# A change to a kernel

A Trainium2 kernel in raw Bass. Each change is traced through the code before it is run; then its result is given, and at the end why.

## The inputs

From the reference program:

~~~python
kernel_name = 'mk_metaformer_d1_conv_nchw256_r4_a75ec5'
_drawn_inputs = setup_inputs
def setup_inputs(seed: int=0):
    np.random.seed(seed)
    _w = jnp.asarray
    def _rec_inputs():
        import jax
        import jax.numpy as jnp
        _gk = jax.random.key(seed)
        x = 7.22e-05 + 1 * jax.random.normal(jax.random.fold_in(_gk, 1), (8, 64, 16, 16), jnp.float32)
        return x
    x = _rec_inputs()
    def _L0_conv_setup():
        import jax, jax.numpy as jnp
        import numpy as np
        key = jax.random.key(seed)
        ks = jax.random.split(key, 7)
        B, C, H, W = (8, 64, 16, 16)
        Ck, Cv, Co = (32, 32, 64)
        s = lambda fan_in: 1.0 / np.sqrt(fan_in)
        return {'x': jax.random.normal(ks[0], (B, C, H, W), dtype=jnp.float32), 'w_kq': jax.random.normal(ks[1], (Ck, C), dtype=jnp.float32) * s(C), 'b_kq': jax.random.normal(ks[2], (Ck,), dtype=jnp.float32) * s(C), 'w_v': jax.random.normal(ks[3], (Cv, C), dtype=jnp.float32) * s(C), 'b_v': jax.random.normal(ks[4], (Cv,), dtype=jnp.float32) * s(C), 'w_o': jax.random.normal(ks[5], (Co, Cv), dtype=jnp.float32) * s(Cv), 'b_o': jax.random.normal(ks[6], (Co,), dtype=jnp.float32) * s(Cv)}
    _L0_conv_all = _L0_conv_setup()
    _L0_conv_in = {k: v for k, v in _L0_conv_all.items() if k in ('w_kq', 'b_kq', 'w_v', 'b_v', 'w_o', 'b_o')}
    del _L0_conv_all
    def _L0_ffn_setup():
        import jax, jax.numpy as jnp
        import numpy as np
        N_EXPERTS = 8
        TOP_K = 2
        key = jax.random.key(seed)
        ks = jax.random.split(key, 5)
        B, T, C, E, H = (8, 512, 64, 8, 682)
        scale = 1.0 / np.sqrt(C)
        return {'x': jax.random.normal(ks[0], (B, T, C), dtype=jnp.float32), 'router_w': jax.random.normal(ks[1], (E, C), dtype=jnp.float32) * scale, 'w1': jax.random.normal(ks[2], (E, H, C), dtype=jnp.float32) * scale, 'w2': jax.random.normal(ks[3], (E, C, H), dtype=jnp.float32) * (1.0 / np.sqrt(H)), 'w3': jax.random.normal(ks[4], (E, H, C), dtype=jnp.float32) * scale}
    _L0_ffn_all = _L0_ffn_setup()
    _L0_ffn_in = {k: v for k, v in _L0_ffn_all.items() if k in ('router_w', 'w1', 'w2', 'w3')}
    del _L0_ffn_all
    return {'x': x, 'L0_conv_w_kq': _L0_conv_in['w_kq'], 'L0_conv_b_kq': _L0_conv_in['b_kq'], 'L0_conv_w_v': _L0_conv_in['w_v'], 'L0_conv_b_v': _L0_conv_in['b_v'], 'L0_conv_w_o': _L0_conv_in['w_o'], 'L0_conv_b_o': _L0_conv_in['b_o'], 'L0_ffn_router_w': _L0_ffn_in['router_w'], 'L0_ffn_w1': _L0_ffn_in['w1'], 'L0_ffn_w2': _L0_ffn_in['w2'], 'L0_ffn_w3': _L0_ffn_in['w3']}
def setup_inputs(seed=0):
    import zlib
    import numpy as np
    out = dict(_drawn_inputs(seed))
    spreads = {}
    factors = {'L0_conv_b_kq': 4.796}
    for name, (base, spread) in spreads.items():
        noise = np.random.default_rng([zlib.crc32(name.encode()), seed]).standard_normal(out[name].shape)
        drawn = base * np.exp(spread * noise) if base else spread * noise
        out[name] = jnp.asarray(drawn.astype(out[name].dtype))
    for name, factor in factors.items():
        out[name] = (out[name] * factor).astype(out[name].dtype)
    return out
~~~

## The kernel

This version passes the check below. Parts that the changes do not touch are left out, as marked.

~~~python
from contextlib import ExitStack
import concourse.bass as bass
from concourse import mybir
F32 = mybir.dt.float32
F32R = mybir.dt.float32r
BF16 = mybir.dt.bfloat16
I32 = mybir.dt.int32
U32 = mybir.dt.uint32
ALU = mybir.AluOpType
ACT = mybir.ActivationFunctionType
AX = mybir.AxisListType
B, C, N = 8, 64, 256
CK = 32
E, H = 8, 682
K_TOP = 2
P = 128
TILES = B * N // P
BLK = 512
NBLK = B * N // BLK
TPB = BLK // P
BPB = BLK // N
EPS = (1e-6, 1e-5)
SLOT = 256
HALVES = SLOT // P
CAP = B * N
NX = (K_TOP * CAP - 1) // SLOT
NT = E + NX
RW = C + 2
ID, GATE = C, C + 1
CHUNKS = -(-H // P)
HP = CHUNKS * P
WW = HP + CHUNKS * C
STEPS = CHUNKS // 2
PARK = K_TOP * CAP
YROWS = PARK + NT * SLOT
WSLOTS = 8
RING = 4
def metaformer(nc, x_tok, projections, value_output, b_o, experts, xs, ys, out):
    with ExitStack() as ctx:
        def sb(name, shape, dt=F32):
            return ctx.enter_context(nc.sbuf_tensor(name, shape, dt))
        def sem(name):
            return ctx.enter_context(nc.semaphore(name))
        bank = [ctx.enter_context(nc.psum_tensor(f"bank{i}", [P, BLK], F32)) for i in range(8)]
        ident = sb("ident", [P, P])
        neg_half = sb("neg_half", [P, TILES])
        ones_row = sb("ones_row", [1, P])
        before = sb("before", [P, P], BF16)
        ones = sb("ones", [P, P], BF16)
        order = sb("order", [P, E])
        base = sb("base", [P, E])
        steps256 = sb("steps256", [P, STEPS + 4])
# ... lines 53 to 63 left out
        x_sb = sb("x_sb", [P, TILES, C])
        x_bias = sb("x_bias", [P, TILES, C])
        t_sb = sb("t_sb", [P, TILES, C])
        xn = sb("xn", [P, TILES, 2, C])
        rows = sb("rows", [P, TILES, K_TOP, RW])
        parts = sb("parts", [P, 2, TILES, 6])
        moments = sb("moments", [P, 2, TILES, 2])
        variance = sb("variance", [P, 2, TILES])
        rstd = sb("rstd", [P, 2, TILES])
        x_hi = sb("x_hi", [P, NBLK, BLK], F32R)
        x_lo = sb("x_lo", [P, NBLK, BLK], F32R)
        t_cols = sb("t_cols", [C, 2, BLK])
        u_sb = sb("u_sb", [P, TILES, C + 1])
        neg_max = sb("neg_max", [P, B, 2])
        bias = sb("bias", [P, C])
        inv_sum = sb("inv_sum", [P, B, 2])
# ... lines 80 to 122 left out
        bk, bv = proj[:, CK + E:], vo[:, 3 * C:]
        x_loaded = [sem("x_loaded_first"), sem("x_loaded_rest")]
        consts_loaded = sem("consts_loaded")
        consts_made, ident_zeroed = sem("consts_made"), sem("ident_zeroed")
        ones_made, tables_made = sem("ones_made"), sem("tables_made")
        dve_step = sem("dve_step")
        dve_consts = sem("dve_consts")
        moments_ready = sem("moments_ready")
        variance_ready = sem("variance_ready")
        rstd_ready = sem("rstd_ready")
        xn_ready = sem("xn_ready")
        xT_done, x_hi_ready, x_lo_ready = sem("xT_done"), sem("x_hi_ready"), sem("x_lo_ready")
        kq_done, kq_hi_ready, kq_lo_ready = sem("kq_done"), sem("kq_hi_ready"), sem("kq_lo_ready")
        kq_stacked = [sem("kq_stacked_act"), sem("kq_stacked_dve")]
        u_done, u_copied = sem("u_done"), sem("u_copied")
        wu_done, bias_done, bias_added = sem("wu_done"), sem("bias_done"), sem("bias_added")
        bias_copied = sem("bias_copied")
# ... lines 140 to 149 left out
        t_cols_ready = sem("t_cols_ready")
        logits_done, logits_read = sem("logits_done"), sem("logits_read")
        taken_ready, carry_ready = sem("taken_ready"), sem("carry_ready")
        rank_done, rank_read = sem("rank_done"), sem("rank_read")
# ... lines 154 to 171 left out
        S_BANK, PT_BANK, O_BANK, U_BANK = bank[0:2], bank[2:4], bank[4], bank[5]
        T_BANK, K_BANK = bank[6], bank[7]
        H1_BANK, H3_BANK, Y_BANK, F_BANK = bank[0:3], bank[3:6], bank[6], bank[7]
        CONST_DMAS = 3
        PER_TILE = 16 * HALVES
        def tiles(k):
            return slice(TPB * k, TPB * (k + 1))
        block = ctx.enter_context(nc.Block())
        @block.sync
        def _(sp):
            own = (tiles(0), slice(TPB, TILES))
            sp.dma_start(x_sb[:, own[0], :], x_tok[:, own[0], :]).then_inc(x_loaded[0], 16)
            sp.dma_start(proj[:], projections).then_inc(consts_loaded, 16)
            sp.dma_start(vo[:], value_output).then_inc(consts_loaded, 16)
            sp.dma_start(bo[:], b_o).then_inc(consts_loaded, 16)
            sp.dma_start(x_sb[:, own[1], :], x_tok[:, own[1], :]).then_inc(x_loaded[1], 16)
            sp.wait_ge(zeros_made, 1)
            for q in range(NBLK):
                sp.dma_start(xs[E * CAP // NBLK * q:E * CAP // NBLK * (q + 1), :].rearrange("(p r) c -> p (r c)", p=P),
                             zeros[:]).then_inc(xs_cleared, 16)
            for e in range(E):
                sp.dma_start(weights[:, e, :], experts[e]).then_inc(w_loaded[e], 16)
            sp.wait_ge(dispatched, 16 * TILES * K_TOP)
            for i in range(E):
                sp.dma_start(x_in[:, i, :, :],
                             xs[CAP * i:CAP * i + SLOT, :].rearrange("(p h) c -> p h c", h=HALVES)
                             ).then_inc(x_in_loaded[i], 16)
            sp.wait_ge(table_ready, 1)
            for i in range(E, NT):
                s = i % WSLOTS
                e = sp.value_load(table[0:1, 0, i - E:i - E + 1], min_val=0, max_val=E - 1)
                r = sp.value_load(table[0:1, 1, i - E:i - E + 1], min_val=0, max_val=E * CAP - SLOT)
                sp.wait_ge(gated, i - WSLOTS + 1)
                sp.dma_start(x_in[:, s, :, :],
                             xs[bass.ds(r, SLOT), :].rearrange("(p h) c -> p h c", h=HALVES)
                             ).then_inc(x_in_loaded[s], 16)
                sp.wait_ge(hid_used, STEPS * (i - WSLOTS + 1))
                sp.dma_start(weights[:, s, :], experts[bass.ds(e, 1)].rearrange("o p c -> p (o c)")
                             ).then_inc(w_loaded[s], 16)
            for r in range(RING):
                sp.wait_ge(y_scattered[r], PER_TILE * len(range(r, NT, RING)))
            by_token = ys[0:PARK, :].rearrange("(p t k) c -> p t k c", t=TILES, k=K_TOP)
            for q in range(NBLK):
                sp.dma_start(y_in[:, tiles(q), :, :], by_token[:, tiles(q), :, :]).then_inc(y_loaded[q], 16)
            for q in range(NBLK):
                sp.wait_ge(result_ready, q + 1)
                for h in range(2):
                    sp.dma_start(out[:, BPB * q:BPB * (q + 1), P * h:P * (h + 1)],
                                 result[C * h:C * (h + 1), BPB * q:BPB * (q + 1), :]).then_inc(stored, 16)
            sp.wait_ge(stored, 16 * 2 * NBLK)
        @block.gpsimd
        def _(pool):
            nc.gpsimd.memset(ident[:], 0.0).then_inc(ident_zeroed, 1)
            nc.gpsimd.memset(neg_half[:], -0.5).then_inc(consts_made, 1)
            nc.gpsimd.memset(zeros[:], 0.0).then_inc(zeros_made, 1)
            pool.wait_ge(ident_zeroed, 1)
            nc.gpsimd.affine_select(out=ident[:], in_=ident[:], compare_op=ALU.not_equal, fill=1.0, base=0,
                                    pattern=[[-1, P]], channel_multiplier=1).then_inc(consts_made, 1)
            def inverse_deviation(norm, k):
                pool.wait_ge(moments_ready, NBLK * norm + k + 1)
                nc.gpsimd.tensor_scalar(variance[:, norm, tiles(k)], moments[:, norm, tiles(k), 1], EPS[norm], None,
                                        ALU.add).then_inc(variance_ready, 1)
                pool.wait_ge(variance_ready, NBLK * norm + k + 1)
                nc.gpsimd.tensor_tensor(rstd[:, norm, tiles(k)], variance[:, norm, tiles(k)], neg_half[:, tiles(k)],
                                        ALU.pow).then_inc(rstd_ready, 1)
            def count_up(dst, pattern, start, per_partition):
                nc.gpsimd.iota(dst, pattern=pattern, base=start, channel_multiplier=per_partition,
                               allow_small_or_imprecise_dtypes=True).then_inc(tables_made, 1)
            def scatter_rows(k):
                pool.wait_ge(pos_ready, k + 1)
                pool.wait_ge(gates_ready, k + 1)
                pool.wait_ge(tn_ready, k + 1)
                if k == 0:
                    pool.wait_ge(xs_cleared, 16 * NBLK)
                for t in range(TPB):
                    for c in range(K_TOP):
                        at = K_TOP * t + c
                        nc.gpsimd.indirect_dma_start(
                            xs, bass.IndirectOffsetOnAxis(ap=pos[:, k, at:at + 1], axis=0),
                            rows[:, TPB * k + t, c, :], None).then_inc(dispatched, 16)
            inverse_deviation(0, 0)
            inverse_deviation(0, 1)
            pool.wait_ge(bias_copied, 1)
            nc.gpsimd.tensor_tensor(x_bias[:], x_sb[:], bias[:].unsqueeze(1).to_broadcast([P, TILES, C]),
                                    ALU.add).then_inc(bias_added, 1)
            for k in range(2, NBLK):
                inverse_deviation(0, k)
            nc.gpsimd.memset(ones[:], 1.0).then_inc(ones_made, 1)
            nc.gpsimd.memset(upto[:], 1.0).then_inc(ones_made, 1)
            count_up(order[:], [[1, E]], 0, 0)
            count_up(carry[:, 0, :], [[CAP // P, E]], 0, 0)
            count_up(rows[:].bitcast(I32)[:, :, :, ID], [[K_TOP, TILES], [1, K_TOP]], 0, TILES * K_TOP)
            pool.wait_ge(ones_made, 2)
            nc.gpsimd.affine_select(out=before[:], in_=ones[:], compare_op=ALU.is_gt, fill=0.0, base=0,
                                    pattern=[[1, P]], channel_multiplier=-1).then_inc(tables_made, 1)
            count_up(base[:], [[CAP, E]], 0, 0)
            count_up(steps256[:], [[SLOT, STEPS + 4]], SLOT, 0)
            count_up(extra_no[:], [[1, NX]], 0, 0)
            count_up(extra_at[:], [[SLOT, NX]], SLOT, 0)
            count_up(slot_no[:], [[1, HALVES]], 0, HALVES)
            count_up(y_row[:], [[SLOT, NT], [1, HALVES]], PARK, HALVES)
            nc.gpsimd.affine_select(out=upto[:], in_=upto[:], compare_op=ALU.is_ge, fill=0.0, base=0,
                                    pattern=[[1, E], [-1, E]], channel_multiplier=0).then_inc(tables_made, 1)
            inverse_deviation(1, 0)
            inverse_deviation(1, 1)
            inverse_deviation(1, 2)
            scatter_rows(0)
            inverse_deviation(1, 3)
            for k in range(1, NBLK):
                scatter_rows(k)
            for i in range(NT):
                pool.wait_ge(gated, i + 1)
                pool.wait_ge(y_row_ready, i + 1)
                for h in range(HALVES):
                    nc.gpsimd.indirect_dma_start(
                        ys, bass.IndirectOffsetOnAxis(ap=y_row[:, i, h:h + 1], axis=0),
                        y_out[:, i % RING, h, :], None).then_inc(y_scattered[i % RING], 16)
        @block.scalar
        def _(act):
            def x_high(k):
                act.wait_ge(xT_done, k + 1)
                nc.scalar.copy(x_hi[:, k, :], T_BANK[:]).then_inc(x_hi_ready, 1)
            def kq_high(k):
                act.wait_ge(kq_done, k + 1)
                if k >= 2:
                    act.wait_ge(sim_done, BPB * (k - 1))
                nc.scalar.activation(kq_left[:, k % 2, :], K_BANK[:], ACT.Identity, bias=bk).then_inc(kq_hi_ready, 1)
            def kq_stack(k):
                act.wait_ge(kq_hi_ready, k + 1)
                for part in (slice(0, CK), slice(2 * CK, 3 * CK)):
                    nc.scalar.copy(kq_right[part, k % 2, :], kq_left[0:CK, k % 2, :]).then_inc(kq_stacked[0], 1)
            def u_copy(k):
                act.wait_ge(u_done, k + 1)
                nc.scalar.copy(u_sb[:, tiles(k), 0:C],
                               U_BANK[:, 0:TPB * C].rearrange("p (t c) -> p t c", c=C)).then_inc(u_copied, 1)
            def exponentials(b):
                act.wait_ge(max_ready, b + 1)
                if b >= 2:
                    act.wait_ge(probsT_done, b - 1)
                for i in range(2):
                    nc.scalar.activation(probs[:, b % 2, i, :], S_BANK[b % 2][:, N * i:N * (i + 1)], ACT.Exp,
                                         bias=neg_max[:, b, i:i + 1]).then_inc(probs_ready, 1)
            def probsT_copy(b):
                act.wait_ge(probsT_done, b + 1)
                if b >= 2:
                    act.wait_ge(attn_done, b - 1)
                nc.scalar.copy(probsT[:, b % 2, :, :], PT_BANK[b % 2][:]).then_inc(probsT_copied[1], 1)
            def t_copy(k):
                act.wait_ge(tnT_done, k + 1)
                if k >= 2:
                    act.wait_ge(logits_done, k - 1)
                nc.scalar.copy(t_cols[:, k % 2, :], T_BANK[0:C, :]).then_inc(t_cols_ready, 1)
            def gate_exponents(k):
                act.wait_ge(shifted, k + 1)
                nc.scalar.activation(expo[:, tiles(k), :], shift[:, tiles(k), :], ACT.Exp).then_inc(exponents, 1)
            x_high(0)
            act.wait_ge(consts_loaded, 16 * CONST_DMAS)
            kq_high(0)
            u_copy(0)
            kq_stack(0)
            exponentials(0)
            exponentials(1)
            x_high(1)
            probsT_copy(1)
            kq_high(1)
            u_copy(1)
            kq_stack(1)
            for k in range(NBLK):
                if k >= 1:
                    probsT_copy(BPB * k + 1)
                if k + 1 < NBLK:
                    exponentials(BPB * (k + 1))
                    exponentials(BPB * (k + 1) + 1)
                if k + 2 < NBLK:
                    x_high(k + 2)
                    kq_high(k + 2)
                    u_copy(k + 2)
                    kq_stack(k + 2)
                if k >= 2:
                    gate_exponents(k - 2)
                if k >= 1:
                    t_copy(k - 1)
            t_copy(NBLK - 1)
            gate_exponents(NBLK - 2)
            gate_exponents(NBLK - 1)
            def columns(i):
                act.wait_ge(x_turned, i + 1)
                if i >= 2:
                    act.wait_ge(h3_done, STEPS * (i - 1))
                nc.scalar.copy(x_cols[:, i % 2, :], F_BANK[:, 0:SLOT]).then_inc(x_cols_ready, 1)
            def silu(g):
                act.wait_ge(h1_done, g + 1)
                if g >= 3:
                    act.wait_ge(hid_done, g - 2)
                nc.scalar.activation(act_sb[:, g % 3, :], H1_BANK[g % 3][:], ACT.Silu).then_inc(silu_done, 1)
            def y_copy(i):
                act.wait_ge(hid_used, STEPS * (i + 1))
                if i >= 2:
                    act.wait_ge(y_turned, i - 1)
                nc.scalar.copy(y_cols[:, i % 2, :], Y_BANK[:, 0:P]).then_inc(y_copied, 1)
            columns(0)
# ... lines 373 to 381 left out
            for q in range(NBLK):
                act.wait_ge(result_turned, q + 1)
                nc.scalar.copy(result[:, BPB * q:BPB * (q + 1), :],
                               bank[q][:, 0:BPB * P].rearrange("p (b n) -> p b n", n=P)).then_inc(result_ready, 1)
        @block.vector
        def _(dve):
            steps = [0]
            def chain(ins):
                steps[0] += 1
                ins.then_inc(dve_step, 1)
                dve.wait_ge(dve_step, steps[0])
            def statistics(norm, k, src):
                for t in range(TPB * k, TPB * (k + 1)):
                    ins = nc.vector.bn_stats(parts[:, norm, t, :], src[:, t, :])
                chain(ins)
                for t in range(TPB * k, TPB * (k + 1)):
                    ins = nc.vector.bn_aggr(moments[:, norm, t, :], parts[:, norm, t, :])
                ins.then_inc(moments_ready, 1)
            def normalise_x(k):
                dve.wait_ge(rstd_ready, k + 1)
                for t in range(TPB * k, TPB * (k + 1)):
                    ins = nc.vector.tensor_scalar(xn[:, t, :, :], x_sb[:, t:t + 1, :].to_broadcast([P, 2, C]), moments[:, 0, t, 0:1],
                                                  rstd[:, 0, t:t + 1], ALU.subtract, ALU.mult)
                ins.then_inc(xn_ready, 1)
            def t_statistics(k):
                dve.wait_ge(t_ready, TPB * (k + 1))
                statistics(1, k, t_sb)
            def normalise_t(k):
                dve.wait_ge(rstd_ready, NBLK + k + 1)
                for t in range(TPB * k, TPB * (k + 1)):
                    ins = nc.vector.tensor_scalar(rows[:, t, :, 0:C], t_sb[:, t:t + 1, :].to_broadcast([P, K_TOP, C]),
                                                  moments[:, 1, t, 0:1], rstd[:, 1, t:t + 1],
                                                  ALU.subtract, ALU.mult)
                ins.then_inc(tn_ready, 1)
            def x_low(k):
                dve.wait_ge(x_hi_ready, k + 1)
                nc.vector.tensor_tensor(x_lo[:, k, :], T_BANK[:], x_hi[:, k, :].bitcast(F32),
                                        ALU.subtract).then_inc(x_lo_ready, 1)
            def kq_low(k):
                dve.wait_ge(kq_hi_ready, k + 1)
                if k >= 2:
                    dve.wait_ge(sim_done, BPB * (k - 1))
                low = kq_left[2 * CK:P, k % 2, :]
                nc.vector.scalar_tensor_tensor(out=low, in0=K_BANK[2 * CK:P, :], scalar=bk[2 * CK:P],
                                               in1=low.bitcast(F32), op0=ALU.add,
                                               op1=ALU.subtract).then_inc(kq_lo_ready, 1)
                dve.wait_ge(kq_lo_ready, k + 1)
                for part in (slice(CK, 2 * CK), slice(3 * CK, P)):
                    nc.vector.tensor_copy(kq_right[part, k % 2, :], kq_left[2 * CK:3 * CK, k % 2, :]
                                          ).then_inc(kq_stacked[1], 1)
            def row_max(b):
                dve.wait_ge(sim_done, b + 1)
                nc.vector.tensor_reduce(neg_max[:, b, :], S_BANK[b % 2][:].rearrange("p (i n) -> p i n", n=N),
                                        AX.X, ALU.max, negate=True).then_inc(max_ready, 1)
            def probsT_copy(b):
                dve.wait_ge(probsT_done, b + 1)
                if b >= 2:
                    dve.wait_ge(attn_done, b - 1)
                nc.vector.tensor_copy(probsT[:, b % 2, :, :], PT_BANK[b % 2][:].rearrange("p (j n) -> p j n", n=N)
                                      ).then_inc(probsT_copied[0], 1)
            def residual(b):
                at = (b % BPB) * 2 * (C + 1)
                o = O_BANK[:, at:at + 2 * (C + 1)].rearrange("p (i c) -> p i c", c=C + 1)
                dve.wait_ge(attn_done, BPB * (b // BPB + 1))
                if b == 0:
                    dve.wait_ge(bias_added, 1)
                nc.vector.reciprocal(inv_sum[:, b, :], o[:, :, C]).then_inc(sum_inverted, 1)
                dve.wait_ge(sum_inverted, b + 1)
                for i in range(2):
                    nc.vector.scalar_tensor_tensor(out=t_sb[:, 2 * b + i, :], in0=o[:, i, 0:C],
                                                   scalar=inv_sum[:, b, i:i + 1], in1=x_bias[:, 2 * b + i, :],
                                                   op0=ALU.mult, op1=ALU.add).then_inc(t_ready, 1)
            def choose(k):
                dve.wait_ge(logits_done, k + 1)
                if k == 0:
                    dve.wait_ge(tables_made, 11)
                logit = U_BANK[:, 0:TPB * E].rearrange("p (t e) -> p t e", e=E)
                for t in range(TPB):
                    ins = nc.vector.max(out=sorted8[:, TPB * k + t, :], in_=logit[:, t, :])
                chain(ins)
                for t in range(TPB):
                    ins = nc.vector.max_index(out=index8[:, t, :], in_max=sorted8[:, TPB * k + t, :],
                                              in_values=logit[:, t, :])
                ins.then_inc(logits_read, 1)
                nc.vector.tensor_tensor(shift[:, tiles(k), :], sorted8[:, tiles(k), :],
                                        sorted8[:, tiles(k), 0:1].to_broadcast([P, TPB, E]),
                                        ALU.subtract).then_inc(shifted, 1)
                dve.wait_ge(logits_read, k + 1)
                chain(nc.vector.tensor_tensor(chosen[:, tiles(k), :, :],
                                              order[:].unsqueeze(1).unsqueeze(1).to_broadcast([P, TPB, K_TOP, E]),
                                              index8[:, :, 0:K_TOP].unsqueeze(3).to_broadcast([P, TPB, K_TOP, E]),
                                              ALU.is_equal))
                nc.vector.tensor_tensor(taken[:, k, :, :], chosen[:, tiles(k), 0, :], chosen[:, tiles(k), 1, :],
                                        ALU.add).then_inc(taken_ready, 1)
                dve.wait_ge(taken_ready, k + 1)
                chain(nc.vector.tensor_reduce(in_block[:], taken[:, k, :, :].rearrange("p t e -> p e t"), AX.X, ALU.add))
                if k >= 1:
                    dve.wait_ge(carry_ready, k)
                nc.vector.tensor_tensor(carry[:, k + 1, :], carry[:, k, :], in_block[:], ALU.add
                                        ).then_inc(carry_ready, 1)
            def weigh(k):
                dve.wait_ge(exponents, k + 1)
                chain(nc.vector.tensor_reduce(total[:, tiles(k)], expo[:, tiles(k), :], AX.X, ALU.add))
                chain(nc.vector.scalar_tensor_tensor(out=share[:, tiles(k)], in0=total[:, tiles(k)], scalar=1e-9,
                                                     in1=expo[:, tiles(k), 1], op0=ALU.mult, op1=ALU.add))
                chain(nc.vector.tensor_tensor(share[:, tiles(k)], share[:, tiles(k)], expo[:, tiles(k), 0], ALU.add))
                chain(nc.vector.reciprocal(share[:, tiles(k)], share[:, tiles(k)]))
                nc.vector.tensor_tensor(rows[:, tiles(k), :, GATE], expo[:, tiles(k), 0:K_TOP],
                                        share[:, tiles(k)].unsqueeze(2).to_broadcast([P, TPB, K_TOP]),
                                        ALU.mult).then_inc(gates_ready, 1)
            def positions(k):
                dve.wait_ge(rank_done, k + 1)
                rank = K_BANK[:, 0:TPB * E].rearrange("p (t e) -> p t e", e=E)
                nc.vector.tensor_tensor(place[:], chosen[:, tiles(k), :, :],
                                        rank.unsqueeze(2).to_broadcast([P, TPB, K_TOP, E]),
                                        ALU.mult).then_inc(rank_read, 1)
                dve.wait_ge(rank_read, k + 1)
                with nc.allow_low_precision(reason="row numbers: whole and below 2^24"):
                    nc.vector.tensor_reduce(pos[:, k, :].rearrange("p (t c) -> p t c", c=K_TOP), place[:], AX.X,
                                            ALU.add).then_inc(pos_ready, 1)
            def occupancy(part):
                count = part.stop - part.start
                dims = [P, count, HALVES]
                chain(nc.vector.tensor_tensor(valid[:, part, :], limit[:, part].unsqueeze(2).to_broadcast(dims),
                                              slot_no[:].unsqueeze(1).to_broadcast(dims), ALU.is_gt))
                nc.vector.tensor_copy(keep[:, part, :], valid[:, part, :]
                                        ).then_inc(keep_ready, 1)
# ... lines 509 to 535 left out
                chain(nc.vector.scalar_tensor_tensor(out=row_at[:], in0=owner[:], scalar=float(CAP), in1=row_at[:],
                                                     op0=ALU.mult, op1=ALU.add))
                chain(nc.vector.tensor_copy(table[:, 0, :], owner[:]))
                nc.vector.tensor_scalar(table[:, 1, :], row_at[:], float(E * CAP - SLOT), None, ALU.min
                                        ).then_inc(table_ready, 1)
                occupancy(slice(E, NT))
            nc.vector.memset(ones_row[:], 1.0).then_inc(dve_consts, 1)
            nc.vector.memset(u_sb[:, :, C:C + 1], 1.0).then_inc(dve_consts, 1)
            dve.wait_ge(x_loaded[0], 16)
            statistics(0, 0, x_sb)
            dve.wait_ge(consts_loaded, 16 * CONST_DMAS)
            whole = proj[:, 0:CK].unsqueeze(1).to_broadcast([P, P // CK, CK])
            chain(nc.vector.tensor_copy(wk[:], whole))
            nc.vector.tensor_tensor(wk[C:P], whole[C:P], wk[C:P].bitcast(F32), ALU.subtract).then_inc(dve_consts, 1)
            normalise_x(0)
            dve.wait_ge(wu_done, 1)
            chain(nc.vector.tensor_copy(wu[:], bank[0][:, 0:C]))
            nc.vector.tensor_tensor(wu[C:P, :], bank[0][C:P, 0:C], wu[C:P, :].bitcast(F32),
                                    ALU.subtract).then_inc(dve_consts, 1)
            dve.wait_ge(bias_done, 1)
            nc.vector.tensor_copy(bias[:], bank[1][:, 0:C]).then_inc(bias_copied, 1)
            x_low(0)
            dve.wait_ge(x_loaded[1], 16)
            statistics(0, 1, x_sb)
            kq_low(0)
# ... lines 561 to 568 left out
            for k in range(NBLK):
                if k >= 1:
                    probsT_copy(BPB * k)
                if k + 1 < NBLK:
                    row_max(BPB * (k + 1))
                    row_max(BPB * (k + 1) + 1)
                if k == 0:
                    normalise_x(2)
                if k >= 1:
                    normalise_t(k - 1)
                if k + 2 < NBLK:
                    x_low(k + 2)
                residual(BPB * k)
                residual(BPB * k + 1)
                t_statistics(k)
                if k + 2 < NBLK:
                    kq_low(k + 2)
                if k + 3 < NBLK:
                    normalise_x(k + 3)
                if k >= 2:
                    weigh(k - 2)
                    positions(k - 2)
                if 1 <= k < NBLK - 1:
                    choose(k - 1)
            normalise_t(NBLK - 1)
            choose(NBLK - 2)
            weigh(NBLK - 2)
            positions(NBLK - 2)
            choose(NBLK - 1)
            weigh(NBLK - 1)
            positions(NBLK - 1)
            tile_table()
            def pair_up(i):
                slot = i % WSLOTS
# ... lines 603 to 637 left out
            for q in range(NBLK):
                dve.wait_ge(y_loaded[q], 16)
                nc.vector.tensor_tensor(total_y[:, tiles(q), :], y_in[:, tiles(q), 0, :], y_in[:, tiles(q), 1, :],
                                        ALU.add).then_inc(pair_added, 1)
                dve.wait_ge(pair_added, q + 1)
                nc.vector.tensor_tensor(total_y[:, tiles(q), :], total_y[:, tiles(q), :], t_sb[:, tiles(q), :],
                                        ALU.add).then_inc(summed, 1)
        @block.tensor
        def _(pe):
            def transpose_x(k):
                pe.wait_ge(xn_ready, k + 1)
                if k >= 1:
                    pe.wait_ge(x_lo_ready, k)
                for t in range(TPB):
                    ins = nc.tensor.transpose(T_BANK[:, P * t:P * (t + 1)], xn[:, TPB * k + t, :, :], ident[:])
                ins.then_inc(xT_done, 1)
            def key_query(k):
                pe.wait_ge(x_hi_ready, k + 1)
                if k >= 1:
                    pe.wait_ge(kq_lo_ready, k)
                nc.tensor.matmul(K_BANK[:], wk[:], x_hi[:, k, :], start=True, stop=False)
                pe.wait_ge(x_lo_ready, k + 1)
                nc.tensor.matmul(K_BANK[:], wk[:], x_lo[:, k, :], start=False, stop=True).then_inc(kq_done, 1)
            def value_out(k):
                if k >= 1:
                    pe.wait_ge(u_copied, k)
                for t in range(TPB):
                    for part, ends_ in ((x_hi, (True, False)), (x_lo, (False, True))):
                        ins = nc.tensor.matmul(U_BANK[:, C * t:C * (t + 1)], part[:, k, P * t:P * (t + 1)],
                                               wu[:], start=ends_[0], stop=ends_[1])
                ins.then_inc(u_done, 1)
            def similarity(b):
                k, i0 = b // BPB, N * (b % BPB)
                pe.wait_ge(kq_stacked[0], 2 * (k + 1))
                pe.wait_ge(kq_stacked[1], 2 * (k + 1))
                if b >= 2:
                    pe.wait_ge(probs_ready, 2 * (b - 1))
                for i in range(2):
                    ins = nc.tensor.matmul(S_BANK[b % 2][:, N * i:N * (i + 1)],
                                           kq_left[:, k % 2, i0 + P * i:i0 + P * (i + 1)],
                                           kq_right[:, k % 2, i0:i0 + N], start=True, stop=True)
                ins.then_inc(sim_done, 1)
            def transpose_probs(b):
                pe.wait_ge(probs_ready, 2 * (b + 1))
                if b >= 2:
                    pe.wait_ge(probsT_copied[b % 2], b // 2)
                for i in range(2):
                    for j in range(2):
                        ins = nc.tensor.transpose(PT_BANK[b % 2][:, N * j + P * i:N * j + P * (i + 1)],
                                                  probs[:, b % 2, i, P * j:P * (j + 1)], ident[:])
                ins.then_inc(probsT_done, 1)
            def attend(b):
                at = (b % BPB) * 2 * (C + 1)
                pe.wait_ge(probsT_copied[b % 2], b // 2 + 1)
                pe.wait_ge(u_copied, b // BPB + 1)
                if b >= 2:
                    pe.wait_ge(t_ready, TPB * (b // BPB))
                for i in range(2):
                    for j in range(2):
                        ins = nc.tensor.matmul(O_BANK[:, at + (C + 1) * i:at + (C + 1) * (i + 1)],
                                               probsT[:, b % 2, j, P * i:P * (i + 1)], u_sb[:, 2 * b + j, :],
                                               start=(j == 0), stop=(j == 1))
                ins.then_inc(attn_done, 1)
            def transpose_t(k):
                pe.wait_ge(tn_ready, k + 1)
                pe.wait_ge(x_lo_ready, NBLK)
                if k >= 1:
                    pe.wait_ge(t_cols_ready, k)
                for t in range(TPB):
                    ins = nc.tensor.transpose(T_BANK[0:C, P * t:P * (t + 1)], rows[:, TPB * k + t, 0, 0:C], ident[:])
                ins.then_inc(tnT_done, 1)
            def route(k):
                pe.wait_ge(t_cols_ready, k + 1)
                pe.wait_ge(u_copied, NBLK)
                if k >= 1:
                    pe.wait_ge(logits_read, k)
                for t in range(TPB):
                    ins = nc.tensor.matmul(U_BANK[:, E * t:E * (t + 1)], t_cols[:, k % 2, P * t:P * (t + 1)],
                                           proj[0:C, CK:CK + E], start=True, stop=True)
                ins.then_inc(logits_done, 1)
            def rank(k):
                pe.wait_ge(taken_ready, k + 1)
                pe.wait_ge(tables_made, 11)
                pe.wait_ge(kq_lo_ready, NBLK)
                if k >= 1:
                    pe.wait_ge(rank_read, k)
                    pe.wait_ge(carry_ready, k)
                nc.tensor.matmul(K_BANK[:, 0:TPB * E], before[:], taken[:, k, :, :], start=True, stop=False)
                for t in range(TPB - 1):
                    nc.tensor.matmul(K_BANK[:, E * (t + 1):TPB * E], ones[:],
                                     taken[:, k, t:t + 1, :].to_broadcast([P, TPB - 1 - t, E]),
                                     start=False, stop=False)
                nc.tensor.matmul(K_BANK[:, 0:TPB * E], ones[:], carry[:, k:k + 1, :].to_broadcast([P, TPB, E]),
                                 start=False, stop=True).then_inc(rank_done, 1)
            pe.wait_ge(consts_loaded, 16 * CONST_DMAS)
            pe.wait_ge(consts_made, 2)
            pe.wait_ge(dve_consts, 2)
            nc.tensor.matmul(bank[0][:, 0:C], wv, wo, start=True, stop=True).then_inc(wu_done, 1)
            nc.tensor.matmul(bank[1][:, 0:C], bv.to_broadcast([CK, P]), wo, start=True, stop=False)
            nc.tensor.matmul(bank[1][:, 0:C], ones_row[:], bo[:], start=False, stop=True).then_inc(bias_done, 1)
            transpose_x(0)
            pe.wait_ge(dve_consts, 4)
            key_query(0)
            value_out(0)
# ... lines 742 to 747 left out
            key_query(1)
            value_out(1)
            for k in range(NBLK):
                if k >= 1:
                    transpose_probs(BPB * k)
                    transpose_probs(BPB * k + 1)
                if k + 1 < NBLK:
                    similarity(BPB * (k + 1))
                    similarity(BPB * (k + 1) + 1)
                attend(BPB * k)
                if k + 2 < NBLK:
                    transpose_x(k + 2)
                attend(BPB * k + 1)
                if k + 2 < NBLK:
                    key_query(k + 2)
                    value_out(k + 2)
                if k >= 1:
                    transpose_t(k - 1)
                if k >= 2:
                    rank(k - 2)
                if k >= 1:
                    route(k - 1)
            transpose_t(NBLK - 1)
            rank(NBLK - 2)
            route(NBLK - 1)
            rank(NBLK - 1)
            pe.wait_ge(logits_read, NBLK)
            pe.wait_ge(carry_ready, NBLK)
            nc.tensor.matmul(U_BANK[:, 0:E], ones[:], carry[:, NBLK, :], start=True, stop=True).then_inc(counted, 1)
            def turn_x(i):
                pe.wait_ge(x_paired, i + 1)
                if i == 0:
                    pe.wait_ge(rank_read, NBLK)
                if i >= 3:
                    pe.wait_ge(gated, i - 2)
# ... lines 783 to 847 left out
def kernel(**inputs):
# ... lines 849 to 858 left out
    arrays = {
        "x_tok": a["x"].reshape(B, C, N // P, P).transpose(3, 0, 2, 1).reshape(P, TILES, C),
        "projections": np.concatenate([np.tile(a["L0_conv_w_kq"].T, (2, 1)), np.tile(a["L0_ffn_router_w"].T, (2, 1)),
                                       np.tile(a["L0_conv_b_kq"], P // CK)[:, None]], axis=1),
# ... lines 863 to 869 left out
    args = [nc.dram_tensor(k, v.shape, F32, kind="ExternalInput").ap() for k, v in arrays.items()]
    out = nc.dram_tensor("out", (B, C, N), F32, kind="ExternalOutput").ap()
    xs = nc.dram_tensor("xs", (E * CAP, RW), F32).ap()
    ys = nc.dram_tensor("ys", (YROWS, C), F32).ap()
# ... lines 874 to 877 left out
~~~

## The check

Each version is built for the chip and then run in the instruction-level simulator with its race detector on. The run must end, and the outputs must be finite and agree with the reference within bounds. A version can fail by a data race, a semaphore race, a deadlock, NaN or inf, wrong values, a read of memory that it has not written, or a refusal by the build. The simulator fills memory that was never written with NaN and refuses most reads of bytes that still belong to an earlier tile.

## Change 1, to the kernel above

~~~diff
--- before.py
+++ after.py
@@ -43,7 +43,6 @@
             return ctx.enter_context(nc.semaphore(name))
         bank = [ctx.enter_context(nc.psum_tensor(f"bank{i}", [P, BLK], F32)) for i in range(8)]
         ident = sb("ident", [P, P])
-        neg_half = sb("neg_half", [P, TILES])
         ones_row = sb("ones_row", [1, P])
         before = sb("before", [P, P], BF16)
         ones = sb("ones", [P, P], BF16)
@@ -68,8 +67,9 @@
         rows = sb("rows", [P, TILES, K_TOP, RW])
         parts = sb("parts", [P, 2, TILES, 6])
         moments = sb("moments", [P, 2, TILES, 2])
-        variance = sb("variance", [P, 2, TILES])
         rstd = sb("rstd", [P, 2, TILES])
+        log_var = sb("log_var", [P, 2, TILES])
+        eps = sb("eps", [P, 2])
         x_hi = sb("x_hi", [P, NBLK, BLK], F32R)
         x_lo = sb("x_lo", [P, NBLK, BLK], F32R)
         t_cols = sb("t_cols", [C, 2, BLK])
@@ -126,10 +126,10 @@
         consts_made, ident_zeroed = sem("consts_made"), sem("ident_zeroed")
         ones_made, tables_made = sem("ones_made"), sem("tables_made")
         dve_step = sem("dve_step")
-        dve_consts = sem("dve_consts")
-        moments_ready = sem("moments_ready")
-        variance_ready = sem("variance_ready")
-        rstd_ready = sem("rstd_ready")
+        dve_consts, eps_made = sem("dve_consts"), sem("eps_made")
+        moments_ready = [sem("moments_x_ready"), sem("moments_t_ready")]
+        log_ready = [sem("log_x_ready"), sem("log_t_ready")]
+        rstd_ready = [sem("rstd_x_ready"), sem("rstd_t_ready")]
         xn_ready = sem("xn_ready")
         xT_done, x_hi_ready, x_lo_ready = sem("xT_done"), sem("x_hi_ready"), sem("x_lo_ready")
         kq_done, kq_hi_ready, kq_lo_ready = sem("kq_done"), sem("kq_hi_ready"), sem("kq_lo_ready")
@@ -222,18 +222,10 @@
         @block.gpsimd
         def _(pool):
             nc.gpsimd.memset(ident[:], 0.0).then_inc(ident_zeroed, 1)
-            nc.gpsimd.memset(neg_half[:], -0.5).then_inc(consts_made, 1)
             nc.gpsimd.memset(zeros[:], 0.0).then_inc(zeros_made, 1)
             pool.wait_ge(ident_zeroed, 1)
             nc.gpsimd.affine_select(out=ident[:], in_=ident[:], compare_op=ALU.not_equal, fill=1.0, base=0,
                                     pattern=[[-1, P]], channel_multiplier=1).then_inc(consts_made, 1)
-            def inverse_deviation(norm, k):
-                pool.wait_ge(moments_ready, NBLK * norm + k + 1)
-                nc.gpsimd.tensor_scalar(variance[:, norm, tiles(k)], moments[:, norm, tiles(k), 1], EPS[norm], None,
-                                        ALU.add).then_inc(variance_ready, 1)
-                pool.wait_ge(variance_ready, NBLK * norm + k + 1)
-                nc.gpsimd.tensor_tensor(rstd[:, norm, tiles(k)], variance[:, norm, tiles(k)], neg_half[:, tiles(k)],
-                                        ALU.pow).then_inc(rstd_ready, 1)
             def count_up(dst, pattern, start, per_partition):
                 nc.gpsimd.iota(dst, pattern=pattern, base=start, channel_multiplier=per_partition,
                                allow_small_or_imprecise_dtypes=True).then_inc(tables_made, 1)
@@ -249,13 +241,9 @@
                         nc.gpsimd.indirect_dma_start(
                             xs, bass.IndirectOffsetOnAxis(ap=pos[:, k, at:at + 1], axis=0),
                             rows[:, TPB * k + t, c, :], None).then_inc(dispatched, 16)
-            inverse_deviation(0, 0)
-            inverse_deviation(0, 1)
             pool.wait_ge(bias_copied, 1)
             nc.gpsimd.tensor_tensor(x_bias[:], x_sb[:], bias[:].unsqueeze(1).to_broadcast([P, TILES, C]),
                                     ALU.add).then_inc(bias_added, 1)
-            for k in range(2, NBLK):
-                inverse_deviation(0, k)
             nc.gpsimd.memset(ones[:], 1.0).then_inc(ones_made, 1)
             nc.gpsimd.memset(upto[:], 1.0).then_inc(ones_made, 1)
             count_up(order[:], [[1, E]], 0, 0)
@@ -272,12 +260,7 @@
             count_up(y_row[:], [[SLOT, NT], [1, HALVES]], PARK, HALVES)
             nc.gpsimd.affine_select(out=upto[:], in_=upto[:], compare_op=ALU.is_ge, fill=0.0, base=0,
                                     pattern=[[1, E], [-1, E]], channel_multiplier=0).then_inc(tables_made, 1)
-            inverse_deviation(1, 0)
-            inverse_deviation(1, 1)
-            inverse_deviation(1, 2)
-            scatter_rows(0)
-            inverse_deviation(1, 3)
-            for k in range(1, NBLK):
+            for k in range(NBLK):
                 scatter_rows(k)
             for i in range(NT):
                 pool.wait_ge(gated, i + 1)
@@ -288,6 +271,15 @@
                         y_out[:, i % RING, h, :], None).then_inc(y_scattered[i % RING], 16)
         @block.scalar
         def _(act):
+            def inverse_deviation(norm, k):
+                act.wait_ge(moments_ready[norm], k + 1)
+                if k == 0:
+                    act.wait_ge(eps_made, 2)
+                nc.scalar.activation(log_var[:, norm, tiles(k)], moments[:, norm, tiles(k), 1], ACT.Ln,
+                                     bias=eps[:, norm:norm + 1]).then_inc(log_ready[norm], 1)
+                act.wait_ge(log_ready[norm], k + 1)
+                nc.scalar.activation(rstd[:, norm, tiles(k)], log_var[:, norm, tiles(k)], ACT.Exp,
+                                     scale=-0.5).then_inc(rstd_ready[norm], 1)
             def x_high(k):
                 act.wait_ge(xT_done, k + 1)
                 nc.scalar.copy(x_hi[:, k, :], T_BANK[:]).then_inc(x_hi_ready, 1)
@@ -324,11 +316,13 @@
             def gate_exponents(k):
                 act.wait_ge(shifted, k + 1)
                 nc.scalar.activation(expo[:, tiles(k), :], shift[:, tiles(k), :], ACT.Exp).then_inc(exponents, 1)
+            inverse_deviation(0, 0)
             x_high(0)
             act.wait_ge(consts_loaded, 16 * CONST_DMAS)
             kq_high(0)
             u_copy(0)
             kq_stack(0)
+            inverse_deviation(0, 1)
             exponentials(0)
             exponentials(1)
             x_high(1)
@@ -336,9 +330,12 @@
             kq_high(1)
             u_copy(1)
             kq_stack(1)
+            inverse_deviation(0, 2)
+            inverse_deviation(0, 3)
             for k in range(NBLK):
                 if k >= 1:
                     probsT_copy(BPB * k + 1)
+                    t_copy(k - 1)
                 if k + 1 < NBLK:
                     exponentials(BPB * (k + 1))
                     exponentials(BPB * (k + 1) + 1)
@@ -347,12 +344,10 @@
                     kq_high(k + 2)
                     u_copy(k + 2)
                     kq_stack(k + 2)
-                if k >= 2:
-                    gate_exponents(k - 2)
-                if k >= 1:
-                    t_copy(k - 1)
+                inverse_deviation(1, k)
+                if k >= 1:
+                    gate_exponents(k - 1)
             t_copy(NBLK - 1)
-            gate_exponents(NBLK - 2)
             gate_exponents(NBLK - 1)
             def columns(i):
                 act.wait_ge(x_turned, i + 1)
@@ -396,9 +391,9 @@
                 chain(ins)
                 for t in range(TPB * k, TPB * (k + 1)):
                     ins = nc.vector.bn_aggr(moments[:, norm, t, :], parts[:, norm, t, :])
-                ins.then_inc(moments_ready, 1)
+                ins.then_inc(moments_ready[norm], 1)
             def normalise_x(k):
-                dve.wait_ge(rstd_ready, k + 1)
+                dve.wait_ge(rstd_ready[0], k + 1)
                 for t in range(TPB * k, TPB * (k + 1)):
                     ins = nc.vector.tensor_scalar(xn[:, t, :, :], x_sb[:, t:t + 1, :].to_broadcast([P, 2, C]), moments[:, 0, t, 0:1],
                                                   rstd[:, 0, t:t + 1], ALU.subtract, ALU.mult)
@@ -407,7 +402,7 @@
                 dve.wait_ge(t_ready, TPB * (k + 1))
                 statistics(1, k, t_sb)
             def normalise_t(k):
-                dve.wait_ge(rstd_ready, NBLK + k + 1)
+                dve.wait_ge(rstd_ready[1], k + 1)
                 for t in range(TPB * k, TPB * (k + 1)):
                     ins = nc.vector.tensor_scalar(rows[:, t, :, 0:C], t_sb[:, t:t + 1, :].to_broadcast([P, K_TOP, C]),
                                                   moments[:, 1, t, 0:1], rstd[:, 1, t:t + 1],
@@ -539,6 +534,8 @@
                 nc.vector.tensor_scalar(table[:, 1, :], row_at[:], float(E * CAP - SLOT), None, ALU.min
                                         ).then_inc(table_ready, 1)
                 occupancy(slice(E, NT))
+            for norm in range(2):
+                nc.vector.memset(eps[:, norm:norm + 1], EPS[norm]).then_inc(eps_made, 1)
             nc.vector.memset(ones_row[:], 1.0).then_inc(dve_consts, 1)
             nc.vector.memset(u_sb[:, :, C:C + 1], 1.0).then_inc(dve_consts, 1)
             dve.wait_ge(x_loaded[0], 16)
@@ -572,28 +569,24 @@
                 if k + 1 < NBLK:
                     row_max(BPB * (k + 1))
                     row_max(BPB * (k + 1) + 1)
+                if k >= 1:
+                    choose(k - 1)
                 if k == 0:
                     normalise_x(2)
-                if k >= 1:
-                    normalise_t(k - 1)
                 if k + 2 < NBLK:
                     x_low(k + 2)
                 residual(BPB * k)
                 residual(BPB * k + 1)
-                t_statistics(k)
+                if k >= 1:
+                    positions(k - 1)
                 if k + 2 < NBLK:
                     kq_low(k + 2)
                 if k + 3 < NBLK:
                     normalise_x(k + 3)
-                if k >= 2:
-                    weigh(k - 2)
-                    positions(k - 2)
-                if 1 <= k < NBLK - 1:
-                    choose(k - 1)
-            normalise_t(NBLK - 1)
-            choose(NBLK - 2)
-            weigh(NBLK - 2)
-            positions(NBLK - 2)
+                t_statistics(k)
+                normalise_t(k)
+                if k >= 1:
+                    weigh(k - 1)
             choose(NBLK - 1)
             weigh(NBLK - 1)
             positions(NBLK - 1)
@@ -648,6 +641,8 @@
                 pe.wait_ge(xn_ready, k + 1)
                 if k >= 1:
                     pe.wait_ge(x_lo_ready, k)
+                if k >= 3:
+                    pe.wait_ge(t_cols_ready, k - 2)
                 for t in range(TPB):
                     ins = nc.tensor.transpose(T_BANK[:, P * t:P * (t + 1)], xn[:, TPB * k + t, :, :], ident[:])
                 ins.then_inc(xT_done, 1)
@@ -655,12 +650,16 @@
                 pe.wait_ge(x_hi_ready, k + 1)
                 if k >= 1:
                     pe.wait_ge(kq_lo_ready, k)
+                if k >= 3:
+                    pe.wait_ge(rank_read, k - 2)
                 nc.tensor.matmul(K_BANK[:], wk[:], x_hi[:, k, :], start=True, stop=False)
                 pe.wait_ge(x_lo_ready, k + 1)
                 nc.tensor.matmul(K_BANK[:], wk[:], x_lo[:, k, :], start=False, stop=True).then_inc(kq_done, 1)
             def value_out(k):
                 if k >= 1:
                     pe.wait_ge(u_copied, k)
+                if k >= 3:
+                    pe.wait_ge(logits_read, k - 2)
                 for t in range(TPB):
                     for part, ends_ in ((x_hi, (True, False)), (x_lo, (False, True))):
                         ins = nc.tensor.matmul(U_BANK[:, C * t:C * (t + 1)], part[:, k, P * t:P * (t + 1)],
@@ -700,7 +699,7 @@
                 ins.then_inc(attn_done, 1)
             def transpose_t(k):
                 pe.wait_ge(tn_ready, k + 1)
-                pe.wait_ge(x_lo_ready, NBLK)
+                pe.wait_ge(x_lo_ready, min(k + 3, NBLK))
                 if k >= 1:
                     pe.wait_ge(t_cols_ready, k)
                 for t in range(TPB):
@@ -708,7 +707,7 @@
                 ins.then_inc(tnT_done, 1)
             def route(k):
                 pe.wait_ge(t_cols_ready, k + 1)
-                pe.wait_ge(u_copied, NBLK)
+                pe.wait_ge(u_copied, min(k + 3, NBLK))
                 if k >= 1:
                     pe.wait_ge(logits_read, k)
                 for t in range(TPB):
@@ -718,7 +717,7 @@
             def rank(k):
                 pe.wait_ge(taken_ready, k + 1)
                 pe.wait_ge(tables_made, 11)
-                pe.wait_ge(kq_lo_ready, NBLK)
+                pe.wait_ge(kq_lo_ready, min(k + 3, NBLK))
                 if k >= 1:
                     pe.wait_ge(rank_read, k)
                     pe.wait_ge(carry_ready, k)
@@ -730,7 +729,7 @@
                 nc.tensor.matmul(K_BANK[:, 0:TPB * E], ones[:], carry[:, k:k + 1, :].to_broadcast([P, TPB, E]),
                                  start=False, stop=True).then_inc(rank_done, 1)
             pe.wait_ge(consts_loaded, 16 * CONST_DMAS)
-            pe.wait_ge(consts_made, 2)
+            pe.wait_ge(consts_made, 1)
             pe.wait_ge(dve_consts, 2)
             nc.tensor.matmul(bank[0][:, 0:C], wv, wo, start=True, stop=True).then_inc(wu_done, 1)
             nc.tensor.matmul(bank[1][:, 0:C], bv.to_broadcast([CK, P]), wo, start=True, stop=False)
@@ -751,24 +750,23 @@
                 if k >= 1:
                     transpose_probs(BPB * k)
                     transpose_probs(BPB * k + 1)
+                if k >= 1:
+                    transpose_t(k - 1)
                 if k + 1 < NBLK:
                     similarity(BPB * (k + 1))
                     similarity(BPB * (k + 1) + 1)
+                if k >= 1:
+                    route(k - 1)
                 attend(BPB * k)
                 if k + 2 < NBLK:
                     transpose_x(k + 2)
                 attend(BPB * k + 1)
+                if k >= 1:
+                    rank(k - 1)
                 if k + 2 < NBLK:
                     key_query(k + 2)
                     value_out(k + 2)
-                if k >= 1:
-                    transpose_t(k - 1)
-                if k >= 2:
-                    rank(k - 2)
-                if k >= 1:
-                    route(k - 1)
             transpose_t(NBLK - 1)
-            rank(NBLK - 2)
             route(NBLK - 1)
             rank(NBLK - 1)
             pe.wait_ge(logits_read, NBLK)
~~~

### Trace

1. Hunks in order.
- `neg_half` and `variance` are removed; `log_var` [P,2,16] and `eps` [P,2] are added.
- `moments_ready`, `rstd_ready` and a new `log_ready` become pairs indexed by norm; `variance_ready` goes and `eps_made` is new.
- Pool loses the `neg_half` memset, which carried one `consts_made` increment, and every `inverse_deviation` call. Its scatter loop becomes `for k in range(NBLK)`.
- ACT gains `inverse_deviation` (Ln, then Exp). Its `t_copy` and `gate_exponents` calls move.
- DVE increments and waits on the paired semaphores, memsets `eps`, and reorders `choose`, `positions`, `normalise_t` and `weigh`.
- PE adds waits in `transpose_x`, `key_query` and `value_out` for k >= 3. It uses `min(k + 3, NBLK)` in `transpose_t`, `route` and `rank`, lowers `consts_made` to 1, and moves `transpose_t`, `route` and `rank` earlier. Banks touched: T_BANK, K_BANK, U_BANK.

2. New operands. `activation(log_var[:, norm, tiles(k)], moments[:, norm, tiles(k), 1], ACT.Ln, bias=eps[:, norm:norm + 1])` reads SBUF fp32, four elements at a step of two, with a [P,1] bias. Exp then uses the immediate scale -0.5, so rstd = exp(-0.5·ln(var+eps)), the same function as the old pow. ACT waits `eps_made` 2, raised by the two DVE memsets, and `log_ready[norm]` k+1 between Ln and Exp. Both operands are legal, and `eps` and `log_var` are written before they are read.

3. `consts_made`. The remaining increment is on the `affine_select` of `ident`, and PE waits for 1. The count matches, and `ident` is complete when the wait passes.

4. Queues, trip k=0. With NBLK=4, TPB=4 and BPB=2, PE runs similarity(2),(3), attend(0), transpose_x(2), attend(1), key_query(2), value_out(2). ACT runs exponentials(2),(3), x_high(2), kq_high(2), u_copy(2), kq_stack(2), inverse_deviation(1,0). DVE runs row_max(2),(3), normalise_x(2), x_low(2), residual(0),(1), kq_low(2), normalise_x(3), t_statistics(0), normalise_t(0). Does `normalise_t(0)`, waiting for `rstd_ready[1]` 1, form a cycle? ACT reaches it after kq_stack(2), which needs `kq_done` 3. That needs `x_lo_ready` 3, which DVE has already issued. There is no cycle.

5. Queues, trip k=1. PE: transpose_probs(2),(3), transpose_t(0) (`tn_ready` 1), similarity(4),(5), route(0), attend(2), transpose_x(3), attend(3), rank(0), key_query(3), value_out(3). ACT: probsT_copy(3), t_copy(0), exponentials(4),(5), x_high(3), kq_high(3), u_copy(3), kq_stack(3), inverse_deviation(1,1), gate_exponents(0). DVE: probsT_copy(2), row_max(4),(5), choose(0), x_low(3), residual(2),(3), positions(0), kq_low(3), t_statistics(1), normalise_t(1), weigh(0). key_query(3) waits `rank_read` 1, from positions(0). That waits `rank_done` 1, from rank(0) earlier on PE, and rank(0) waits `taken_ready` 1 from choose(0). value_out(3) waits `logits_read` 1, also from choose(0). Everything is available in order.

6. Last trip and tail. At k=3 DVE does choose(2), positions(2), normalise_t(3), weigh(2), then choose(3), weigh(3), positions(3). ACT does gate_exponents(2) in the loop and (3) after it. PE does rank(2), then transpose_t(3), route(3), rank(3). Each index 0 to 3 occurs once, so removing the `NBLK - 2` tail calls loses nothing.

7. Shared PSUM banks. T_BANK: transpose_t(0) waits `x_lo_ready` 3, and x_low(2) itself follows `x_hi_ready` 3, so both readers of block 2 are done; transpose_x(3) waits `t_cols_ready` 1; transpose_t(1) waits `x_lo_ready` 4. K_BANK: rank(0) waits `kq_lo_ready` 3, which follows kq_high(2); key_query(3) waits `rank_read` 1. U_BANK: route(0) waits `u_copied` 3, value_out(3) waits `logits_read` 1, route(1) waits `u_copied` 4. Every turnover has a completed reader behind it.

8. Waits that left Pool with the removed blocks. Before the change, Pool ran `inverse_deviation(0, 0)` and `inverse_deviation(0, 1)` ahead of the `x_bias` addition. The second waited `moments_ready` 2. That increment comes from `statistics(0, 1, x_sb)`, which DVE issues after `dve.wait_ge(x_loaded[1], 16)`. Thus Pool was ordered behind both loads of `x_sb`. Now Pool's only preceding waits are `ident_zeroed` 1 and `pool.wait_ge(bias_copied, 1)`, followed by `nc.gpsimd.tensor_tensor(x_bias[:], x_sb[:], ...)` over all 16 tiles.

9. Does `bias_copied` imply `x_loaded[1]`? DVE's printed order is `x_loaded[0]`, statistics(0,0), `consts_loaded`, the `wk` work, normalise_x(0), `wu_done`, the `wu` work, `bias_done`, the copy with `.then_inc(bias_copied, 1)`, x_low(0), and only then `dve.wait_ge(x_loaded[1], 16)`. So the increment precedes that wait. The other branches into it are `bias_done` and `wu_done` (PE waits for `consts_loaded`, `consts_made` 1, `dve_consts` 2) and `rstd_ready[0]` 1 (ACT waits for `moments_ready[0]` 1, `eps_made` 2). None mentions `x_loaded[1]`.

10. Does the DMA queue order it instead? SP issues the load of `x_sb[:, 4:16, :]` last of the first five, after the constants, and `consts_loaded` 48 covers only proj, vo and bo. The Trainium skill's DMA page says completion is not FIFO per issuing engine and that only the completion semaphore shows data has landed; here the load is even issued after those transfers. Pool's read of tiles 4 to 15 and that DMA's write therefore have no ordering path. The hidden DVE lines after kq_low(0) lie later in the DVE queue than `bias_copied`, so they cannot add one.

11. The remaining removed Pool waits. `scatter_rows` still waits `pos_ready`, `gates_ready` and `tn_ready`. Its ID column was written by Pool's iota, and `pos_ready` follows choose(0), which waits `tables_made` 11. Counting the increments (order, carry, ID, before, base, steps256, extra_no, extra_at, slot_no, y_row, upto) gives 11. This path is safe.

12. Partly unseen code: the hidden DVE prelude must run statistics(0,2) and (0,3) before DVE needs ACT's main loop; its order is not printed, so nothing is concluded from it.

13. Weighing. The queues, bank turnovers and counts hold on the printed lines. The one fault is the lost ordering between the second `x_sb` load and Pool's `x_bias` read, missing on every schedule. If the load were late, unwritten bytes could be read too, but the unordered pair exists regardless of timing. The forecast is a data race on `x_sb`.

Verdict before the run: it fails with a data race (chance of passing: 4 in 100).

### Result

The version failed with a data race.

~~~text
RaceCondition: Single-core race (core 0)
READ(x_sb) without proper synchronization with prior op WRITE(x_sb) that updates x_loaded_rest to 16, but this READ only waited on x_loaded_rest >= 0. The prior op is SDMA packets on HWDGE queue of SP (qSPDynamicHW) engines 0,1,2,3,4,5,6,7,8,9,10,11,12,13,14,15 (#4 on engine 0).
Prior Instruction I-56 :  SP DMACopy out=[dt.float32@x_sb_set+256:[[1024, 128], [1, 768]]] in=[dt.float32@x_tok_set+256:[[1024, 128], [1, 768]]] queue=qSPDynamicHW mode=Copy oob_is_err=True cce_op=AluOpType.bypass single_packet=False ant_dge_precooked=True  update:S[x_loaded_rest]+=16
Current Instruction I-560 :  PL TensorTensor wait:S[bias_copied]>=1 out=[dt.float32@x_bias_set:[[1024, 128], [1, 1024]]] in=[dt.float32@x_sb_set:[[1024, 128], [1, 1024]], dt.float32@bias_set:[[64, 128], [0, 16], [1, 64]]] op=AluOpType.add  update:S[bias_added]++1
~~~

## Trying a fix

Steps 8 to 10 found this: I-56 is the SP load of `x_sb` from element 256, tile 4, and I-560 is Pool's 1024-element `x_bias` addition, whose `x_loaded_rest` count is 0. Pool needs its own wait for 16; no other printed reader lost one.

~~~diff
--- before.py
+++ after.py
@@ -243,4 +243,5 @@
                             rows[:, TPB * k + t, c, :], None).then_inc(dispatched, 16)
             pool.wait_ge(bias_copied, 1)
+            pool.wait_ge(x_loaded[1], 16)
             nc.gpsimd.tensor_tensor(x_bias[:], x_sb[:], bias[:].unsqueeze(1).to_broadcast([P, TILES, C]),
                                     ALU.add).then_inc(bias_added, 1)
~~~

The wait for 16 puts the whole second load before Pool's read, and `bias_copied` already follows DVE's wait on the first load. The DMA is issued by SP without depending on Pool, so no cycle can form, and no count or space changes. What remains is a second fault that the first report hid, in the reordered queues, the turnovers of the three banks or the unprinted DVE prelude; steps 4 to 7 found none. Chance of passing: 88 in 100.

The patched version passed the check.

The pass confirms that a Pool wait for the full 16 removes the race and that the check finds no second fault behind it; the patched version was not run on a chip. The patch cures the fault and keeps the whole change. Since the one add reads all 16 tiles, it needs both loads in any case, so the wait orders nothing that the add could do without.

## Why change 1 failed

The deciding rule comes from the message and is backed by the Trainium skill's DMA page: a read of bytes that a DMA writes must be ordered behind that DMA's completion, shown here by the full count of `x_loaded_rest`. Before the change, Pool's wait for `moments_ready` 2 in `inverse_deviation(0, 1)` carried that order.

A chip is exposed too: if the load is late, the add can read stale bytes and put wrong sums into `x_bias` tiles 4 to 15. Whether the load would be late on a chip was not tested.

The trace in hindsight. The forecast was right, and by the reported cause. Steps 8 to 10 decided it, and they hold: the removed Pool wait, DVE's order of `bias_copied` before `x_loaded[1]`, and the load's own semaphore. Step 12 rightly left the unprinted DVE prelude open. The queue and bank findings of steps 4 to 7 agree with the patched version, which keeps those queues and turnovers, adds one Pool wait and passes in the simulator.

To carry over. When work moves from one engine to another, list the waits that leave the old queue and check, for each later instruction there, whether its remaining waits, directly or through another engine, still order it behind the accesses to its operands that the old waits covered. Where such an access is a DMA's write, a wait for the DMA's full count gives that order; a partial count does not.
